# A change to a kernel

A Trainium2 kernel in Tile. Each change is traced through the code before it is run; then its result is given, and at the end why.

## The inputs

From the reference program:

~~~python
kernel_name = 'mk_conv_seq_d4_conv_nchw192_4d2840'
~~~

The reference program's inputs, by name, type and shape:

~~~text
x: float32 [4, 192, 64, 64]
L0_conv_gamma1: float32 [192]
L0_conv_beta1: float32 [192]
L0_conv_gamma2: float32 [192]
L0_conv_beta2: float32 [192]
L0_conv_temperature: float32 [6, 1, 1]
L0_conv_w_qkv: float32 [576, 192]
L0_conv_w_proj: float32 [192, 192]
L0_conv_w_p: float32 [18, 192, 3, 3]
L0_conv_b_p: float32 [18]
L0_conv_w_d: float32 [192, 192, 3, 3]
L0_conv_w_fc1: float32 [192, 768]
L0_conv_b_fc1: float32 [768]
L0_conv_w_fc2: float32 [768, 192]
L0_conv_b_fc2: float32 [192]
L1_conv_g_w: float32 [96, 192]
L1_conv_g_b: float32 [96]
L1_conv_theta_w: float32 [96, 192]
L1_conv_theta_b: float32 [96]
L1_conv_phi_w: float32 [96, 192]
L1_conv_phi_b: float32 [96]
L1_conv_W_w: float32 [192, 96]
L1_conv_W_b: float32 [192]
L2_conv_n1g: float32 [192]
L2_conv_n1b: float32 [192]
L2_conv_qkv_w: float32 [576, 192]
L2_conv_qkv_b: float32 [576]
L2_conv_temp: float32 [6, 1, 1]
L2_conv_rpb: float32 [225, 6]
L2_conv_proj_w: float32 [192, 192]
L2_conv_proj_b: float32 [192]
L2_conv_hft_w: float32 [192, 1, 3, 3]
L2_conv_hft_b: float32 [192]
L2_conv_n2g: float32 [192]
L2_conv_n2b: float32 [192]
L2_conv_fc1_w: float32 [768, 192]
L2_conv_fc1_b: float32 [768]
L2_conv_sgn_g: float32 [384]
L2_conv_sgn_b: float32 [384]
L2_conv_sg_w: float32 [384, 1, 3, 3]
L2_conv_sg_b: float32 [384]
L2_conv_fc2_w: float32 [192, 384]
L2_conv_fc2_b: float32 [192]
L3_conv_w1: float32 [48, 192]
L3_conv_gamma: float32 [48]
L3_conv_beta: float32 [48]
L3_conv_running_mean: float32 [48]
L3_conv_running_var: float32 [48]
L3_conv_w2: float32 [1728, 48]
L3_conv_b2: float32 [1728]
L3_conv_bias: float32 [192]
~~~

## The kernel

This version passes the check below. Parts that the changes do not touch are left out, as marked.

~~~python
from contextlib import ExitStack
import numpy as np
import concourse.bass as bass
import concourse.tile as tile
from concourse import mybir
from concourse.masks import make_identity
from concourse._compat import with_exitstack
F32 = mybir.dt.float32
I32 = mybir.dt.int32
AF = mybir.ActivationFunctionType
ALU = mybir.AluOpType
AX = mybir.AxisListType
PSUM = bass.MemoryType.PSUM
DRAM = bass.MemoryType.DRAM
B, C, H, W = 4, 192, 64, 64
HW = H * W
P = 96
NCH = 8
CN = HW // NCH
HEADS = 6
NEG = -1.0e30
WP = 66
NT = 33
XNW = WP * WP + 4
# ... lines 25 to 29 left out
QN, G, EXTRA = 256, 4, 2
NQ, NG = HW // QN, HW // 128 // G
WS, STRIDE, PAD = 8, 6, 3
NWIN = 11
SW = STRIDE * NWIN + 2
WG = 4
# ... lines 36 to 46 left out
GATE_PE, HFT_PE = (0, 1), (0, 1, 2, 3, 4)
@with_exitstack
def conv_seq_kernel(ctx: ExitStack, tc: tile.TileContext, a, out: bass.AP):
    nc = tc.nc
    big = ctx.enter_context(tc.tile_pool(name="big", bufs=2))
    wpool = ctx.enter_context(tc.tile_pool(name="weights", bufs=1))
    stats = ctx.enter_context(tc.tile_pool(name="stats", bufs=2))
    dram = ctx.enter_context(tc.tile_pool(name="tables", bufs=1, space=DRAM))
    def const(shape, name):
        return wpool.tile(shape, F32, tag=name, name=name)
    def load(name, shape, src):
        t = const(shape, name)
        nc.sync.dma_start(out=t, in_=src)
        return t
    n96 = sum(2 * n for _, n in _V96) + len(_V96_ONE)
    v96 = load("v96", [P, n96], a["v96"])
    V = {}
    at = 0
    for name, n in _V96:
        V[name] = v96[:, at : at + 2 * n].rearrange("p (k n) -> p k n", k=2)
        at += 2 * n
    for name in _V96_ONE:
        V[name] = v96[:, at : at + 1]
        at += 1
    n128 = sum(m * n for _, m, n in _V128)
    v128 = load("v128", [128, n128], a["v128"])
    at = 0
# ... lines 74 to 96 stand in the diff
        return t
    def thick(name, m, pool):
# ... lines 99 to 120 stand in the diff
    nc.sync.dma_start(out=qkvT[:P], in_=a["qkvT"].rearrange("(k p) n -> p k n", p=P))
    nc.sync.dma_start(out=qkvT[P : P + 1, 1, :], in_=a["qkvb"])
    bias = const([128, 3, 2, WS * WS], "bias")
    N1 = 2 * WS - 1
    with tc.tile_pool(name="rpb", bufs=1) as rp:
# ... lines 126 to 132 left out
        for e in range(HEADS):
            for ix in range(WS):
                rows = shifted[:, e, :].rearrange("p (r c) -> p r c", c=N1)[:, WS - 1 - ix : 2 * WS - 1 - ix, 0:WS]
# ... lines 136 to 166 left out
    def folded(name, gamma, beta, bias_):
        n = a[name].shape[1]
        to = dram.tile([P, 2, n], F32, tag=f"scaled_{name}", name=f"scaled_{name}")
        b2 = const([128, n // 128], f"bias_{name}")
        with tc.tile_pool(name="fold", bufs=1) as fp, tc.tile_pool(name="foldps", bufs=1, space=PSUM) as pp:
# ... lines 172 to 184 left out
    fc1_dram, fc1_bias = folded("fc1", V["l0_g2"], V["l0_b2"], V["l0_bfc1"])
    fc1b_dram, fc1b_bias = folded("fc1T", V["l2_n2g"], V["l2_n2b"], V["l2_fc1b"])
    with tc.tile_pool(name="foldq", bufs=1, space=PSUM) as pp:
# ... lines 188 to 198 left out
    def diagonals(name, w, m, taps, pool):
        p = w.shape[0]
        t = pool.tile([p, m, len(taps), p], F32, tag=f"diag_{name}", name=f"diag_{name}")
        for k in range(m):
            for j, tap in enumerate(taps):
                nc.gpsimd.tensor_scalar_mul(t[:, k, j, :], ident[:p, :p], w[:, k, tap : tap + 1])
        return t
    outb = const([P, 2], "outb")
    with tc.tile_pool(name="outb", bufs=1, space=PSUM) as pp:
# ... lines 208 to 212 left out
    with tc.tile_pool(name="zero", bufs=1) as zp:
        zero = zp.tile([128, 4 * C], F32, tag="zero", name="zero")
        nc.gpsimd.memset(zero, 0.0)
        for i in range(2):
            t = dram.tile([TROWS, 4 * C], F32, tag=f"table{i}", name=f"table{i}")
            first, last = 2 * WP + 2, WP + 1 + NT * 128
            nc.sync.dma_start(out=t[0:128], in_=zero)
            nc.sync.dma_start(out=t[128:first], in_=zero[: first - 128])
            nc.sync.dma_start(out=t[last : last + 128], in_=zero)
# ... lines 222 to 228 stand in the diff
        pv = ps.tile([128, 512], F32, tag=tag, name=f"pv_{name}", bufs=1)[:, 0:q]
        for k in range(m):
            for j in range(4):
# ... lines 232 to 236 left out
        nc.scalar.activation(r, pv, AF.Sqrt, bias=eps)
        nc.vector.reciprocal(r, r)
        return r
    def spread_quarters(r, n, p, ps, name):
        pb = ps.tile([128, 512], F32, tag="n", name=f"pb_{name}")[:p, :n]
        for j in range(4):
            nc.tensor.matmul(pb[:, bass.ts(j, n // 4)], lhsT=spread[:, j, :p], rhs=r, start=True, stop=True)
        return pb
    def layer_norm_steps(src, n, dst, sb, ps, name, affine=None, rows=None, tag="v", bufs=2):
        pm = ps.tile([128, 512], F32, tag="n", name=f"pm_{name}")[:P, :n]
# ... lines 247 to 252 stand in the diff
        yield
        r = inverse_deviation(sq, n, mean192, sb, ps, name, tag)
        yield
        pb = spread_quarters(r, n, P, ps, name)
        for k in range(2):
            of, to, r = d[:, k, :], dst[:, k] if rows else dst[:, k, :], pb
            if rows:
                of, r = (t.rearrange("p (r c) -> p r c", r=rows) for t in (of, r))
            if affine is None:
                nc.vector.tensor_tensor(to, of, r, ALU.mult)
# ... lines 263 to 274 stand in the diff
        idx = pool.tile([128, NT, 9], I32, name=f"idx_{b}", tag="idx")
        xn = big.tile([P, 2, XNW], F32, tag="x", name=f"xn_{b}")
        xnv = xn[:, :, 0 : WP * WP].rearrange("p k (r c) -> p k r c", r=WP)
        for k in range(2):
            nc.gpsimd.memset(xn[:, k, 0:MID], 0.0)
            nc.gpsimd.memset(xn[:, k, 65 * WP : XNW], 0.0)
            nc.gpsimd.memset(
                xn[:, k, 2 * WP - 1 : 65 * WP - 1].rearrange("p (r c) -> p r c", c=WP)[:, :, 0:2], 0.0
            )
            nc.gpsimd.memset(xnv[:, k, 64, 65:66], 0.0)
        with ExitStack() as s:
            sb = s.enter_context(tc.tile_pool(name="l0a", bufs=2))
            s1 = s.enter_context(tc.tile_pool(name="l0a1", bufs=1))
            ps = s.enter_context(tc.tile_pool(name="l0aps", bufs=2, space=PSUM))
            for i in range(NCH):
                xi = sb.tile([P, 2, CN], F32, tag="xi", name=f"xi_{b}_{i}")
                nc.sync.dma_start(out=xi, in_=given(b)[:, :, bass.ts(i, CN)])
                layer_norm(
# ... lines 293 to 298 stand in the diff
                for j in range(G):
                    t0 = (g * G + j) * 128 + MID
                    pt = ps.tile([128, C], F32, tag="tr", name=f"pt_{b}_{g}_{j}")
                    for k in range(2):
                        nc.tensor.transpose(pt[:, bass.ts(k, P)], xn[:, k, t0 : t0 + 128], ident[:P, :P])
                    nc.scalar.copy(tt[:, j, :], pt)
                for q in range(4):
                    e = g * G * 128 + (2 - q // 2) * WP + 2 - q % 2
# ... lines 307 to 342 left out
            nc.vector.tensor_scalar(pos, fr, -1.0, 1.0, ALU.mult, ALU.add)
            nc.vector.scalar_tensor_tensor(
                fl[:, :, 0:9], fl[:, :, 0:9], float(WP), fl[:, :, 9:18], ALU.mult, ALU.add
            )
            nc.vector.tensor_scalar(idx, fl[:, :, 0:9], float(MID), None, ALU.add)
        return pos, fr, idx
    def gather(b, s, at, m2):
# ... lines 350 to 355 stand in the diff
        hs = keep.tile([128, 15, C], F32, tag="hs", name=f"hs_{b}")
        count = 0
        for taps in TAPS:
            acc = [ps.tile([128, 512], F32, tag=f"h{h}", name=f"h{h}_{b}_{taps[0]}") for h in range(2)]
            for t in range(NT):
                e = t * 128 + MID
                xo = sb.tile([128, 2, C], F32, tag="xo", name=f"xo_{b}_{t}_{taps[0]}")
                if len(taps) == 2:
# ... lines 364 to 395 left out
        sb = s.enter_context(tc.tile_pool(name="l0c", bufs=1))
        pg = ps.tile([128, 512], F32, tag="h0", name=f"pg_{b}")[:P, 0 : 2 * C].rearrange("p (k o) -> p k o", k=2)
        for c in range(2):
            for m in range(14):
                rows = slice(0, 128 if m < 13 else 64)
# ... lines 401 to 405 left out
        ts = sb.tile([P, 2, C], F32, tag="ts", name=f"ts_{b}")
# ... lines 407 to 416 left out
        for c in range(2):
            pu = ps.tile([128, 512], F32, tag=f"h{c}", name=f"pu_{b}_{c}")[:P, 0 : 2 * C].rearrange("p (m c) -> p m c", m=2)
            for m, (w, split) in enumerate(((wkT, wk_long), (wvT, wv_long))):
                cols = bass.ts(c, P)
# ... lines 421 to 456 left out
        for h in range(2):
            nc.vector.tensor_scalar_mul(att[:, h, :], att[:, h, :], den[:, h : h + 1])
            pw = ps.tile([128, 512], F32, tag=f"h{h}", name=f"pw_{b}_{h}")[:P, 0:C]
            nc.tensor.matmul(pw, lhsT=att[:, h, :], rhs=wprojT[:, h, :], start=True, stop=True)
            nc.vector.tensor_scalar_mul(wc[:, h, :], pw, rv[:, h : h + 1])
            yield
        for k in range(2):
            pm = ps.tile([128, 512], F32, tag=f"h{k}", name=f"pm2_{b}_{k}")[:P, 0:C]
            for h in range(2):
                nc.tensor.matmul(
                    pm, lhsT=wv[:, h, bass.ts(k, P)], rhs=wc[:, h, :], start=h == 0, stop=h == 1
# ... lines 468 to 533 stand in the diff
            keep = s.enter_context(tc.tile_pool(name="l1", bufs=1))
            sb = s.enter_context(tc.tile_pool(name="l1a", bufs=2))
            ps = s.enter_context(tc.tile_pool(name="l1ps", bufs=2, space=PSUM))
            ps1 = s.enter_context(tc.tile_pool(name="l1ps1", bufs=1, space=PSUM))
            step = 0
            if beside is not None:
                beside = beside(s)
            sc = big.tile([128, NG, G, QN], F32, tag="x", name=f"sc_{b}")
            if beside is None:
                extra = NG
                se = big.tile([128, extra, G, QN], F32, tag="x", name=f"se_{b}")
            else:
                extra = EXTRA
                se = keep.tile([128, extra, G, QN], F32, name=f"se_{b}", tag="se")
            slots = [sc[:, g] for g in range(NG)] + [se[:, g] for g in range(extra)]
            xs, ths, tops = {}, {}, {}
            def slot(i, g):
# ... lines 551 to 557 stand in the diff
                ths[i] = sb.tile([P, QN], F32, tag="th", name=f"ths_{b}_{i}")
                nc.scalar.activation(ths[i], p, AF.Identity, bias=V["l1_thetab"])
            def score(i, g):
                p = ps.tile([128, G, QN], F32, tag="s", name=f"s_{b}_{i}_{g}")
                for t in range(G):
                    nc.tensor.matmul(p[:, t, :], lhsT=ph[:, bass.ts(G * g + t, 128)], rhs=ths[i], start=True, stop=True)
                to = slot(i, g)
                nc.scalar.copy(to, p)
# ... lines 566 to 588 left out
            def finish(i, y):
                rd = sb.tile([P + 1, QN], F32, tag="rd", name=f"rd_{b}_{i}")
                nc.vector.reciprocal(rd[P : P + 1, :], y[P : P + 1, :])
                pd = ps1.tile([P, QN], F32, tag="a", name=f"pd_{b}_{i}")
                nc.tensor.matmul(pd, lhsT=ones[P : P + 1, :P], rhs=rd[P : P + 1, :], start=True, stop=True)
                nc.vector.tensor_tensor(y[:P], y[:P], pd, ALU.mult)
                x = xs.pop(i)
                for h in range(2):
# ... lines 597 to 603 stand in the diff
                    i, g = divmod(k, NG)
                    if g == 0:
                        load(i)
# ... lines 607 to 634 left out
    def windows(b, oi, load_image):
        inside = slice(PAD, PAD + W)
        with ExitStack() as s:
            sb = s.enter_context(tc.tile_pool(name="l2a", bufs=2))
            s1 = s.enter_context(tc.tile_pool(name="l2a1", bufs=1))
            ps = s.enter_context(tc.tile_pool(name="l2aps", bufs=1, space=PSUM))
            ps2 = s.enter_context(tc.tile_pool(name="l2aps2", bufs=2, space=PSUM))
            sets = []
            for j in range(2):
                xs = s1.tile([P + 1, 2, WS, SW], F32, tag=f"xs{j}", name=f"xs{j}_{b}")
# ... lines 645 to 654 left out
            given, norms, xws, qws = {}, {}, {}, {}
            def new_rows(wr):
                top = STRIDE * wr - PAD
                r0, r1 = (PAD if wr == 0 else WS - STRIDE), min(WS, H - top)
                return r0, r1, top + r0
# ... lines 660 to 666 stand in the diff
                    norms[wr] = layer_norm_steps(
                        given.pop(wr), (r1 - r0) * W, sets[wr % 2][0][:P, :, r0:r1, inside], s1, ps, f"l2n1_{b}_{wr}",
                        rows=r1 - r0, tag="n", bufs=1,
                    )
                next(norms[wr], None)
            def shared(wr, i):
                to, of = sets[wr % 2][i], sets[1 - wr % 2][i]
                r1 = new_rows(wr)[1]
# ... lines 675 to 680 left out
            def project_rows(wr, h):
                xs, qs, ks = sets[wr % 2]
                r0, r1, _ = new_rows(wr)
                rows, n = slice(r0, r1), (r1 - r0) * W
# ... lines 685 to 708 left out
            def scores(wr, g):
                qw, ks = qws[wr], sets[wr % 2][2]
                p = ps.tile([128, 3, 512], F32, tag="s", name=f"s_{b}_{wr}_{g}")
                for w in range(WG):
                    of = min(WG * g + w, NWIN - 1)
                    for h in range(2):
                        for e in range(3):
                            rows = slice(32 * e, 32 * e + 32)
# ... lines 717 to 736 left out
                sums = sb.tile([128, WG // 2, HEADS], F32, tag="sums", name=f"es_{b}_{wr}_{g}")
# ... lines 738 to 783 left out
            def collect(wr):
# ... lines 785 to 789 left out
                if wr > 0:
                    prev = ots.pop(wr - 1)
                    for of in ((slice(0, P + HEADS), 0), (slice(0, P), 1)):
                        to = ot[of + (slice(0, WS - STRIDE),)]
                        nc.gpsimd.tensor_add(to, to, prev[of + (slice(STRIDE, WS),)])
            def ended(wr):
                top = STRIDE * wr - PAD
                last = top + STRIDE if wr < NWIN - 1 else H
# ... lines 798 to 810 left out
            def finish(wr, h):
                d0, d1, n, at = ended(wr)
# ... lines 813 to 822 left out
            load(0)
            load(1)
            with tc.manual_schedule():
                for wr in range(2):
                    for _ in range(3):
                        norm(wr)
                    shared(wr, 0)
                for h in range(2):
# ... lines 831 to 846 stand in the diff
                            if due is not None:
                                outputs(*due)
                                if g == 0 and pair == 0:
                                    collect(wr - 1)
                            due = ops
                            if g == 0 and wr + 1 < NWIN:
                                project_rows(wr + 1, pair)
                            if wr > 0 and g == 1 and pair == 0:
# ... lines 855 to 860 stand in the diff
                            for i in (1, 2):
                                shared(wr + 1, i)
                            queries(wr + 1)
                            inputs(wr + 1)
                        if g == 2 and wr + 2 < NWIN:
# ... lines 866 to 873 left out
    def strips(held):
        tiles = {}
        def get(i):
            if i not in tiles:
                t = tiles[i] = held[:, i % held.shape[1]]
                nc.gpsimd.memset(t[:, :, :, 0:1], 0.0)
                nc.gpsimd.memset(t[:, :, :, W + 1 : W + 2], 0.0)
                if i == 0:
                    nc.gpsimd.memset(t[:, :, 0, 1 : W + 1], 0.0)
                if i == NCH - 1:
                    nc.gpsimd.memset(t[:, :, 9, 1 : W + 1], 0.0)
            return tiles[i]
        def share(i):
            if i > 0:
                nc.gpsimd.tensor_copy(get(i - 1)[:, :, 9, 1 : W + 1], get(i)[:, :, 1, 1 : W + 1])
                nc.gpsimd.tensor_copy(get(i)[:, :, 0, 1 : W + 1], get(i - 1)[:, :, 8, 1 : W + 1])
        return get, share
    def depthwise(strip, w, k, diag, taps, acc, ps, name):
# ... lines 892 to 920 stand in the diff
                        )
                    nc.scalar.activation(pr[:, h, :], p, AF.Identity, bias=V["l2_projb"][:, h])
                sums = [pr.rearrange("p k n -> p (k n)").rearrange("p (r c) -> p r c", c=W)]
                for lev in range(3):
                    src = sums[-1]
                    nr, ncol = src.shape[1], src.shape[2]
                    pairs = src.rearrange("p (r e) c -> p e r c", e=2)
# ... lines 928 to 943 left out
                for k in range(2):
                    nc.scalar.activation(
                        t[:, k, 1:9, 1 : W + 1], pr[:, k, :].rearrange("p (r c) -> p r c", c=W), AF.Copy, scale=3.0
                    )
                    for e in range(2):
                        to = t[:, k, 1 + e : 9 : 2, 1 : W + 1].rearrange("p r (c f) -> p r c f", f=2)
                        mean = sums[1][:, 4 * k : 4 * k + 4, :]
                        nc.vector.tensor_tensor(to, to, mean.unsqueeze(3).to_broadcast([P, 4, 32, 2]), ALU.subtract)
                share(i)
# ... lines 953 to 984 stand in the diff
                        nc.tensor.matmul(
                            p, lhsT=fc1b[:, k, bass.ts(m, 128)], rhs=hn[:, k, :], start=k == 0, stop=k == 1
                        )
                    nc.scalar.activation(
                        (z1 if m < 3 else z2)[:, m % 3, :], p, AF.Gelu, bias=fc1b_bias[:, m : m + 1]
                    )
            def gate(i):
                z2 = z2s.pop(i)
# ... lines 993 to 1002 left out
                for m in range(3):
                    nc.scalar.activation(
                        t[:, m, 1:9, 1 : W + 1], z2[:, m, :].rearrange("p (r c) -> p r c", c=W), AF.Identity,
                        bias=V["l2_sgnb"][:, m], scale=V["l2_sgng"][:, m],
                    )
                share(i)
            def narrow(i):
                cols = bass.ts(i, CN)
# ... lines 1011 to 1017 stand in the diff
                for h in range(2):
                    p = ps.tile([128, CN], F32, tag="h", name=f"f2_{b}_{i}_{h}")[:P]
                    for m in range(3):
                        nc.tensor.matmul(p, lhsT=fc2b[:, m, bass.ts(h, P)], rhs=z1[:, m, :], start=m == 0, stop=m == 2)
                    nc.vector.scalar_tensor_tensor(
                        x[:, h, cols], p, V["l2_fc2b"][:, h], x[:, h, cols], ALU.add, ALU.add,
                        accum_out=sums[:, h, i : i + 1],
# ... lines 1025 to 1050 stand in the diff
            t = s1.tile([48, 2], F32, name=f"t_{b}", tag="t")
            nc.scalar.activation(t[:, 1:2], rvar, AF.Sqrt, bias=eps[:48])
            nc.vector.reciprocal(t[:, 1:2], t[:, 1:2])
# ... lines 1054 to 1060 stand in the diff
                        pw[:, h, tap : tap + 1], lhsT=w2T[:, tap, bass.ts(h, P)], rhs=t[:, 0:1], start=True, stop=True
                    )
            w = s1.tile([P, 2, 4], F32, name=f"w3_{b}", tag="w")
            nc.vector.tensor_tensor(w, pw, V["l3_b2"][:, :, 0:4], ALU.add)
            xv = x.rearrange("p k (r c) -> p k r c", c=W)
            dst = out[b].rearrange("(k p) h w -> p k (h w)", p=P)
            R = 16
            for i in range(H // R):
# ... lines 1069 to 1071 left out
                for k in range(2):
                    src = xv[:, k, R * i : R * i + R]
                    up = xv[:, k, R * i - 1 + a0 : R * i + R - 1]
                    nc.vector.tensor_scalar(
                        ov[:, k, :, 1:W], src[:, :, 0 : W - 1], w[:, k, 3:4], V["l3_bias"][:, k], ALU.mult, ALU.add
                    )
                    nc.vector.tensor_copy(ov[:, k, :, 0:1], V["l3_bias"][:, k].unsqueeze(1).to_broadcast([P, R, 1]))
                    for tap, to, of in (
                        (1, ov[:, k, a0:, :], up),
                        (0, ov[:, k, a0:, 1:W], up[:, :, 0 : W - 1]),
                        (2, ov[:, k, a0:, 0 : W - 1], up[:, :, 1:W]),
# ... lines 1083 to 1088 stand in the diff
            done = 0
            def go(step):
                nonlocal done
                upto = GATHER_STEPS + 1 if step is None else GATHER_STEPS * step // (NQ * NG)
                while done < upto:
                    done += 1
# ... lines 1095 to 1100 stand in the diff
        sb = s.enter_context(tc.tile_pool(name="l0first", bufs=1))
        m2 = stats.tile([P, 2, C], F32, tag="m2", name="m2_0")
# ... lines 1103 to 1131 stand in the diff
    return np.concatenate([v[0], v[1]], axis=1)
def _arrays(i):
    T = lambda v: np.ascontiguousarray(v.T)
    vec = {
        "l0_g1": i["L0_conv_gamma1"], "l0_b1": i["L0_conv_beta1"], "l0_g2": i["L0_conv_gamma2"],
        "l0_b2": i["L0_conv_beta2"], "l0_bfc2": i["L0_conv_b_fc2"],
# ... lines 1138 to 1151 left out
    tap = np.arange(9)
    p0 = np.concatenate(
# ... lines 1154 to 1191 left out
~~~

## The check

Each version is built for the chip and then run in the instruction-level simulator with its race detector on. The run must end, and the outputs must be finite and agree with the reference within bounds. A version can fail by a data race, a semaphore race, a deadlock, NaN or inf, wrong values, a read of memory that it has not written, or a refusal by the build. The simulator fills memory that was never written with NaN and refuses most reads of bytes that still belong to an earlier tile. Tile gives a tile its slot at its first write; tiles of one tag take their slots in the order in which the code first writes them, while other ready work may be reordered; a deadlock over slots is found when the kernel is built.

## Change 1, to the kernel above

~~~diff
--- before.py
+++ after.py
@@ -74,23 +74,8 @@
     for name, m, n in _V128:
         V[name] = v128[:, at : at + m * n].rearrange("p (m n) -> p m n", m=m)
         at += m * n
-    wp = const([P, 2, 9, 32], "wp")
-    nc.vector.memset(wp, 0.0)
-    for k in range(2):
-        nc.sync.dma_start(out=wp[:, k, :, 0:18], in_=a["wp"][P * k : P * k + P])
-    bp = const([128, 1], "bp")
-    nc.vector.memset(bp, 0.0)
-    for q in range(4):
-        nc.sync.dma_start(out=bp[32 * q : 32 * q + 18, :], in_=a["bp"])
-    p0 = load("p0", [128, NT, 18], a["p0"])
     def halves(name, pool=None):
-        n = a[name].shape[1]
-        src = a[name].rearrange("(k p) n -> p k n", p=P)
-        if pool is None:
-            return load(name, [P, 2, n], src)
-        t = pool.tile([P, 2, n], F32, tag=name, name=name)
-        nc.sync.dma_start(out=t, in_=src)
-        return t
+        return halves_of(name, a[name].rearrange("(k p) n -> p k n", p=P), pool or wpool)
     def halves_of(name, src, pool):
         t = pool.tile(list(src.shape), F32, tag=name, name=name)
         nc.sync.dma_start(out=t, in_=src)
@@ -99,22 +84,6 @@
         t = pool.tile([128, m, a[name].shape[1]], F32, tag=name, name=name)
         nc.sync.dma_start(out=t, in_=a[name].rearrange("(m p) n -> p m n", p=128))
         return t
-    wkT = halves("wkT")
-    def long(name):
-        n = a[name].shape[1]
-        lo, hi = const([128, n], f"{name}_lo"), const([128, n], f"{name}_hi")
-        nc.sync.dma_start(out=lo, in_=a[name][64:C])
-        nc.sync.dma_start(out=hi[64:128], in_=a[name][0:64])
-        return lo, hi
-    wk_long, wv_long = long("wkT"), long("wvT")
-    wd = const([128, 14, C], "wd")
-    nc.sync.dma_start(out=wd[:, 0:14:3, :], in_=a["wd"][0:128, 0:9:2, :])
-    nc.sync.dma_start(out=wd[0:64, 1:14:3, :], in_=a["wd"][128:C, 0:9:2, :])
-    nc.sync.dma_start(out=wd[64:128, 1:12:3, :], in_=a["wd"][0:64, 1:9:2, :])
-    nc.sync.dma_start(out=wd[:, 2:12:3, :], in_=a["wd"][64:C, 1:9:2, :])
-    wvT = halves("wvT")
-    wv = halves("wv")
-    wprojT = halves("wprojT")
     thetaT, phiT, gT = halves("thetaT"), halves("phiT"), halves("gT")
     wW = load("wW", [P, C], a["wW"])
     qkvT = const([P + 1, 2, 3 * C], "qkvT")
@@ -222,7 +191,7 @@
             nc.sync.dma_start(out=t[last + 128 : TROWS], in_=zero[: TROWS - last - 128])
             tables.append(t)
     xn_drams = [dram.tile([P, 2, XNW], F32, tag=f"xnd{i}", name=f"xnd{i}") for i in range(2)]
-    x_dram = dram.tile([P, 2, HW], F32, tag="xd", name="xd")
+    x_drams = [dram.tile([P, 2, HW], F32, tag=f"xd{i}", name=f"xd{i}") for i in range(2)]
     def inverse_deviation(sq, n, mean, sb, ps, name, tag):
         p, m, _ = sq.shape
         q = n // 4
@@ -247,6 +216,7 @@
         for k in range(2):
             nc.tensor.matmul(pm, lhsT=mean192, rhs=src[:, k, :], start=k == 0, stop=k == 1)
         d = sb.tile([P, 2, 512], F32, tag="ln_d", name=f"d_{name}", bufs=bufs)[:, :, :n]
+        dst = d if dst is None else dst
         nc.vector.tensor_tensor(d, src, pm.unsqueeze(1).to_broadcast([P, 2, n]), ALU.subtract)
         sq = sb.tile([P, 2, 512], F32, tag="ln_sq", name=f"sq_{name}")[:, :, :n]
         nc.scalar.activation(sq, d, AF.Square)
@@ -263,12 +233,17 @@
             else:
                 nc.vector.tensor_tensor(of, of, r, ALU.mult)
                 nc.scalar.activation(to, of, AF.Identity, bias=affine[1][:, k], scale=affine[0][:, k])
+        return dst
     def layer_norm(*args, **kw):
-        for _ in layer_norm_steps(*args, **kw):
-            pass
+        steps = layer_norm_steps(*args, **kw)
+        while True:
+            try:
+                next(steps)
+            except StopIteration as end:
+                return end.value
     def given(b):
         return a["x"][b].rearrange("(k p) h w -> p k (h w)", p=P)
-    def offsets(b, pool):
+    def offsets(b, pool, beside=None):
         table = tables[b % len(tables)]
         pos = pool.tile([128, NT, 18], F32, name=f"pos_{b}", tag="pos")
         fr = pool.tile([128, NT, 18], F32, name=f"fr_{b}", tag="fr")
@@ -293,6 +268,18 @@
                     xi, CN, xnv[:, :, 1 + 8 * i : 9 + 8 * i, 1:65], sb, ps, f"l0_{b}_{i}",
                     affine=(V["l0_g1"], V["l0_b1"]), rows=8,
                 )
+                if beside is not None:
+                    beside()
+            wp = s1.tile([P, 2, 9, 32], F32, tag="wp", name=f"wp_{b}")
+            nc.gpsimd.memset(wp, 0.0)
+            for k in range(2):
+                nc.sync.dma_start(out=wp[:, k, :, 0:18], in_=a["wp"][P * k : P * k + P])
+            bp = s1.tile([128, 1], F32, tag="bp", name=f"bp_{b}")
+            nc.gpsimd.memset(bp, 0.0)
+            for q in range(4):
+                nc.sync.dma_start(out=bp[32 * q : 32 * q + 18, :], in_=a["bp"])
+            p0 = s1.tile([128, NT, 18], F32, tag="p0", name=f"p0_{b}")
+            nc.sync.dma_start(out=p0, in_=a["p0"])
             G, T = 11, 3
             for g in range(NT // G):
                 tt = sb.tile([128, G, C], F32, tag="tt", name=f"tt_{b}_{g}")
@@ -350,6 +337,19 @@
         table = tables[b % len(tables)]
         pos, fr, idx = at
         keep = s.enter_context(tc.tile_pool(name="l0k", bufs=1))
+        wkT, wvT, wv, wprojT = (halves(n, keep) for n in ("wkT", "wvT", "wv", "wprojT"))
+        def long(name):
+            n = a[name].shape[1]
+            lo, hi = (keep.tile([128, n], F32, tag=f"{name}_{i}", name=f"{name}_{i}_{b}") for i in range(2))
+            nc.sync.dma_start(out=lo, in_=a[name][64:C])
+            nc.sync.dma_start(out=hi[64:128], in_=a[name][0:64])
+            return lo, hi
+        wk_long, wv_long = long("wkT"), long("wvT")
+        wd = keep.tile([128, 14, C], F32, tag="wd", name=f"wd_{b}")
+        nc.sync.dma_start(out=wd[:, 0:14:3, :], in_=a["wd"][0:128, 0:9:2, :])
+        nc.sync.dma_start(out=wd[0:64, 1:14:3, :], in_=a["wd"][128:C, 0:9:2, :])
+        nc.sync.dma_start(out=wd[64:128, 1:12:3, :], in_=a["wd"][0:64, 1:9:2, :])
+        nc.sync.dma_start(out=wd[:, 2:12:3, :], in_=a["wd"][64:C, 1:9:2, :])
         sb = s.enter_context(tc.tile_pool(name="l0b", bufs=3))
         ps = s.enter_context(tc.tile_pool(name="l0bps", bufs=1, space=PSUM))
         ring = big.tile([128, RING, 2, 2, C], F32, tag="x", name=f"ring_{b}")
@@ -468,66 +468,74 @@
                 )
             nc.scalar.copy(m2[:, k, :], pm)
             yield
-    def mlp0(b, m2, pool):
-        ph = pool.tile([P, HW], F32, name=f"ph_{b}", tag="ph")
-        gx = pool.tile([128, HW // 128, P + 1], F32, name=f"gx_{b}", tag="gx")
+    def mlp0(b, m2, pool, sb, ps):
+        fc1, fc2 = halves_of("fc1", fc1_dram, pool), thick("fc2", 6, pool)
+        xs, hns = {}, {}
+        def load(i):
+            x = pool.tile([P, 2, CN], F32, tag="x", name=f"xa_{b}_{i}", bufs=2)
+            nc.sync.dma_start(out=x, in_=given(b)[:, :, bass.ts(i, CN)])
+            xn = pool.tile([P, 2, 8, WP], F32, tag="xn", name=f"xb_{b}_{i}", bufs=2)
+            r = (1 + 8 * i) * WP
+            nc.sync.dma_start(out=xn.rearrange("p k r c -> p k (r c)"), in_=xn_drams[b % 2][:, :, r : r + 8 * WP])
+            xs[i] = x, xn
+        def attend(i):
+            x, xn = xs[i]
+            for h in range(2):
+                p = ps.tile([128, CN], F32, tag="h", name=f"o_{b}_{i}_{h}")[:P]
+                for k in range(2):
+                    nc.tensor.matmul(
+                        p.rearrange("p (r c) -> p r c", c=W), lhsT=m2[:, k, bass.ts(h, P)], rhs=xn[:, k, :, 1:65],
+                        start=k == 0, stop=k == 1,
+                    )
+                nc.vector.tensor_tensor(x[:, h, :], x[:, h, :], p, ALU.add)
+            hns[i] = layer_norm(x, CN, None, sb, ps, f"l0m_{b}_{i}")
+        load(0)
+        attend(0)
+        yield 6.0
+        for i in range(NCH):
+            x, _ = xs[i]
+            if i + 1 < NCH:
+                load(i + 1)
+                attend(i + 1)
+                yield 6.0
+            hn = hns.pop(i)
+            gl = pool.tile([128, 6, CN], F32, tag="gl", name=f"gl_{b}_{i}")
+            for m in range(6):
+                p = ps.tile([128, CN], F32, tag="h", name=f"h_{b}_{i}_{m}")
+                for k in range(2):
+                    nc.tensor.matmul(p, lhsT=fc1[:, k, bass.ts(m, 128)], rhs=hn[:, k, :], start=k == 0, stop=k == 1)
+                nc.scalar.activation(gl[:, m, :], p, AF.Gelu, bias=fc1_bias[:, m : m + 1])
+                if m == 2:
+                    yield 5.1
+            yield 5.1
+            for h in range(2):
+                p = ps.tile([128, CN], F32, tag="h", name=f"o2_{b}_{i}_{h}")[:P]
+                for m in range(6):
+                    nc.tensor.matmul(p, lhsT=fc2[:, m, bass.ts(h, P)], rhs=gl[:, m, :], start=m == 0, stop=m == 5)
+                nc.vector.scalar_tensor_tensor(x[:, h, :], p, V["l0_bfc2"][:, h], x[:, h, :], ALU.add, ALU.add)
+                if h == 0:
+                    yield 5.1
+            nc.sync.dma_start(out=x_drams[b % 2][:, :, bass.ts(i, CN)], in_=x)
+            del xs[i]
+            yield 5.1
+    def keys(b, ph, gx, sb, ps):
         nc.gpsimd.memset(gx[:, :, P : P + 1], 1.0)
-        with ExitStack() as s:
-            w = s.enter_context(tc.tile_pool(name="l0w", bufs=1))
-            sb = s.enter_context(tc.tile_pool(name="l0d", bufs=2))
-            ps = s.enter_context(tc.tile_pool(name="l0dps", bufs=2, space=PSUM))
-            fc1, fc2 = halves_of("fc1", fc1_dram, w), thick("fc2", 6, w)
-            gls = big.tile([128, 2, 6, CN], F32, tag="x", name=f"gl_{b}")
-            def before(i):
-                x = sb.tile([P, 2, CN], F32, tag="x", name=f"xa_{b}_{i}", bufs=3)
-                nc.sync.dma_start(out=x, in_=given(b)[:, :, bass.ts(i, CN)])
-                xn = sb.tile([P, 2, 8, WP], F32, tag="xn", name=f"xb_{b}_{i}")
-                r = (1 + 8 * i) * WP
-                nc.sync.dma_start(out=xn.rearrange("p k r c -> p k (r c)"), in_=xn_drams[b % 2][:, :, r : r + 8 * WP])
-                for h in range(2):
-                    p = ps.tile([P, 8, 64], F32, tag="o", name=f"o_{b}_{i}_{h}")
-                    for k in range(2):
-                        nc.tensor.matmul(
-                            p, lhsT=m2[:, k, bass.ts(h, P)], rhs=xn[:, k, :, 1:65], start=k == 0, stop=k == 1
-                        )
-                    nc.vector.tensor_tensor(x[:, h, :], x[:, h, :], p.rearrange("p r c -> p (r c)"), ALU.add)
-                hn = sb.tile([P, 2, CN], F32, tag="hn", name=f"hn_{b}_{i}")
-                layer_norm(x, CN, hn, sb, ps, f"l0m_{b}_{i}")
-                return x, hn
-            following = before(0)
-            for i in range(NCH):
-                cols = bass.ts(i, CN)
-                x, hn = following
-                if i + 1 < NCH:
-                    following = before(i + 1)
-                gl = gls[:, i % 2]
-                for m in range(6):
-                    p = ps.tile([128, CN], F32, tag="h", name=f"h_{b}_{i}_{m}", bufs=3)
-                    for k in range(2):
-                        nc.tensor.matmul(
-                            p, lhsT=fc1[:, k, bass.ts(m, 128)], rhs=hn[:, k, :], start=k == 0, stop=k == 1
-                        )
-                    nc.scalar.activation(gl[:, m, :], p, AF.Gelu, bias=fc1_bias[:, m : m + 1])
-                for h in range(2):
-                    p = ps.tile([P, 8, 64], F32, tag="o", name=f"o2_{b}_{i}_{h}").rearrange("p r c -> p (r c)")
-                    for m in range(6):
-                        nc.tensor.matmul(
-                            p, lhsT=fc2[:, m, bass.ts(h, P)], rhs=gl[:, m, :], start=m == 0, stop=m == 5
-                        )
-                    nc.vector.scalar_tensor_tensor(x[:, h, :], p, V["l0_bfc2"][:, h], x[:, h, :], ALU.add, ALU.add)
-                nc.sync.dma_start(out=x_dram[:, :, cols], in_=x)
-                p = ps.tile([P, CN], F32, tag="o", name=f"tp_{b}_{i}")
+        for i in range(NCH):
+            cols = bass.ts(i, CN)
+            x = sb.tile([P, 2, CN], F32, tag="x", name=f"xk_{b}_{i}")
+            nc.sync.dma_start(out=x, in_=x_drams[b % 2][:, :, cols])
+            p = ps.tile([128, CN], F32, tag="k", name=f"tp_{b}_{i}")[:P]
+            for k in range(2):
+                nc.tensor.matmul(p, lhsT=phiT[:, k, :], rhs=x[:, k, :], start=k == 0, stop=k == 1)
+            nc.scalar.activation(ph[:, cols], p, AF.Identity, bias=V["l1_phib"])
+            p = ps.tile([128, CN], F32, tag="k", name=f"g_{b}_{i}")[:, : 4 * P].rearrange("p (j c) -> p j c", j=4)
+            for j in range(4):
                 for k in range(2):
-                    nc.tensor.matmul(p, lhsT=phiT[:, k, :], rhs=x[:, k, :], start=k == 0, stop=k == 1)
-                nc.scalar.activation(ph[:, cols], p, AF.Identity, bias=V["l1_phib"])
-                p = ps.tile([128, 4, P], F32, tag="h", name=f"g_{b}_{i}", bufs=3)
-                for j in range(4):
-                    for k in range(2):
-                        nc.tensor.matmul(
-                            p[:, j, :], lhsT=x[:, k, bass.ts(j, 128)], rhs=gT[:, k, :], start=k == 0, stop=k == 1
-                        )
-                nc.vector.tensor_copy(gx[:, bass.ts(i, 4), 0:P], p)
-        return ph, gx
+                    nc.tensor.matmul(
+                        p[:, j, :], lhsT=x[:, k, bass.ts(j, 128)], rhs=gT[:, k, :], start=k == 0, stop=k == 1
+                    )
+            nc.vector.tensor_copy(gx[:, bass.ts(i, 4), 0:P], p)
+            yield
     def layer1(b, kv, beside):
         ph, gx = kv
         with ExitStack() as s:
@@ -551,7 +559,7 @@
                 return slots[(i * NG + g) % len(slots)]
             def load(i):
                 x = xs[i] = sb.tile([P, 2, QN], F32, tag="x", name=f"xc_{b}_{i}", bufs=4)
-                nc.sync.dma_start(out=x, in_=x_dram[:, :, bass.ts(i, QN)])
+                nc.sync.dma_start(out=x, in_=x_drams[b % 2][:, :, bass.ts(i, QN)])
                 p = ps1.tile([P, QN], F32, tag="a", name=f"th_{b}_{i}")
                 for k in range(2):
                     nc.tensor.matmul(p, lhsT=thetaT[:, k, :], rhs=x[:, k, :], start=k == 0, stop=k == 1)
@@ -597,7 +605,7 @@
                     p = ps1.tile([P, QN], F32, tag="a", name=f"wy_{b}_{i}_{h}")
                     nc.tensor.matmul(p, lhsT=wW[:, bass.ts(h, P)], rhs=y[:P], start=True, stop=True)
                     nc.vector.scalar_tensor_tensor(x[:, h, :], p, outb[:, h : h + 1], x[:, h, :], ALU.add, ALU.add)
-                nc.sync.dma_start(out=x_dram[:, :, bass.ts(i, QN)], in_=x)
+                nc.sync.dma_start(out=x_drams[b % 2][:, :, bass.ts(i, QN)], in_=x)
             mbs, ahead, ends = {}, len(slots), []
             def next_scores(k):
                 if k < NQ * NG:
@@ -660,7 +668,7 @@
             def load(wr):
                 r0, r1, at = new_rows(wr)
                 t = given[wr] = sb.tile([P, 2, 512], F32, tag="xr", name=f"xr_{b}_{wr}")[:, :, 0 : (r1 - r0) * W]
-                nc.sync.dma_start(out=t, in_=x_dram[:, :, at * W : (at + r1 - r0) * W])
+                nc.sync.dma_start(out=t, in_=x_drams[b % 2][:, :, at * W : (at + r1 - r0) * W])
             def norm(wr):
                 r0, r1, _ = new_rows(wr)
                 if wr not in norms:
@@ -831,16 +839,19 @@
                     project_rows(0, h)
                 queries(0)
                 inputs(0)
+                load(2)
                 ex = exponentials(0, 0, scores(0, 0))
                 due = None
                 for wr in range(NWIN):
                     for g in range(groups):
                         nxt = (wr, g + 1) if g + 1 < groups else (wr + 1, 0)
+                        if wr + 2 < NWIN and g == 0:
+                            norm(wr + 2)
                         if nxt[0] < NWIN:
                             sc = scores(*nxt)
-                        if wr + 2 < NWIN:
-                            if g == 0:
-                                load(wr + 2)
+                        if wr + 3 < NWIN and g == 1:
+                            load(wr + 3)
+                        if wr + 2 < NWIN and g == 2:
                             norm(wr + 2)
                         for pair in range(WG // 2):
                             ops = turned(wr, g, pair, ex)
@@ -855,6 +866,8 @@
                                 inverses(wr - 1)
                             if wr > 0 and g == 2:
                                 finish(wr - 1, pair)
+                        if wr + 2 < NWIN and g == 1:
+                            norm(wr + 2)
                         if nxt[0] < NWIN:
                             ex = exponentials(*nxt, sc)
                         if g == 0 and wr + 1 < NWIN:
@@ -892,29 +905,34 @@
         parts = strip.shape[0]
         def src(tap):
             return strip[:, k, tap // 3 : tap // 3 + 8, tap % 3 : tap % 3 + W]
-        p = ps.tile([128, CN], F32, tag="t", name=name)[:parts]
-        for j, tap in enumerate(taps):
-            nc.tensor.matmul(p, lhsT=diag[:, k, j, :], rhs=src(tap), start=j == 0, stop=j == len(taps) - 1)
-        p, to = (t.rearrange("p (r c) -> p r c", c=W) for t in (p, acc))
-        last = p
+        to = acc.rearrange("p (r c) -> p r c", c=W)
+        last = None
+        if taps:
+            p = ps.tile([128, CN], F32, tag="t", name=name)[:parts]
+            for j, tap in enumerate(taps):
+                nc.tensor.matmul(p, lhsT=diag[:, k, j, :], rhs=src(tap), start=j == 0, stop=j == len(taps) - 1)
+            last = p.rearrange("p (r c) -> p r c", c=W)
         for tap in range(9):
-            if tap not in taps:
+            if tap in taps:
+                continue
+            if last is None:
+                nc.vector.tensor_scalar_mul(to, src(tap), w[:, k, tap : tap + 1])
+            else:
                 nc.vector.scalar_tensor_tensor(to, src(tap), w[:, k, tap : tap + 1], last, ALU.mult, ALU.add)
-                last = to
-    def project(b, x, oi):
+            last = to
+    def project(b, x, oi, ps, taps):
         with ExitStack() as s:
             sb = s.enter_context(tc.tile_pool(name="l2b", bufs=2))
-            ps = s.enter_context(tc.tile_pool(name="l2bps", bufs=2, space=PSUM))
             s1 = s.enter_context(tc.tile_pool(name="l2b1", bufs=1))
             projT = halves("projT", s1)
-            hft_diag = diagonals("hft", V["l2_hftw"], 2, HFT_PE, s1)
+            hft_diag = diagonals("hft", V["l2_hftw"], 2, taps, s1) if taps else None
             get, share = strips(s1.tile([P, 3, 2, 10, W + 2], F32, tag="hft", name=f"hft_{b}"))
             prs = {}
             def first(i):
                 pr = sb.tile([P, 2, CN], F32, tag="pr", name=f"pr_{b}_{i}", bufs=3)
                 prs[i] = pr
                 for h in range(2):
-                    p = ps.tile([P, CN], F32, tag="p", name=f"pp_{b}_{i}_{h}")
+                    p = ps.tile([128, CN], F32, tag="h", name=f"pp_{b}_{i}_{h}")[:P]
                     for k in range(2):
                         nc.tensor.matmul(
                             p, lhsT=projT[:, k, bass.ts(h, P)], rhs=oi[:, k, bass.ts(i, CN)], start=k == 0, stop=k == 1
@@ -953,32 +971,31 @@
             def second(i):
                 acc = sb.tile([P, 2, CN], F32, tag="acc", name=f"ha_{b}_{i}")
                 for k in range(2):
-                    depthwise(get(i), V["l2_hftw"], k, hft_diag, HFT_PE, acc[:, k, :], ps, f"ht_{b}_{i}_{k}")
+                    depthwise(get(i), V["l2_hftw"], k, hft_diag, taps, acc[:, k, :], ps, f"ht_{b}_{i}_{k}")
                     nc.scalar.activation(acc[:, k, :], acc[:, k, :], AF.Sigmoid, bias=V["l2_hftb"][:, k])
                 cols = bass.ts(i, CN)
                 nc.vector.tensor_tensor(acc, acc, prs.pop(i), ALU.mult)
                 nc.vector.tensor_tensor(x[:, :, cols], x[:, :, cols], acc, ALU.add)
             for i in range(NCH):
                 first(i)
+                yield 4.0
                 if i > 0:
                     second(i - 1)
+                    yield 11.0
             second(NCH - 1)
-    def mlp(b, x, sums):
+            yield 11.0
+    def mlp(b, x, sums, sb, ps, taps):
         with ExitStack() as s:
-            sb = s.enter_context(tc.tile_pool(name="l2c", bufs=2))
             s1 = s.enter_context(tc.tile_pool(name="l2c1", bufs=1))
-            ps = s.enter_context(tc.tile_pool(name="l2cps", bufs=2, space=PSUM))
             fc1b, fc2b = halves_of("fc1T", fc1b_dram, s1), thick("fc2T", 3, s1)
-            gate_diag = diagonals("gate", V["l2_sgw"], 3, GATE_PE, s1)
+            gate_diag = diagonals("gate", V["l2_sgw"], 3, taps, s1) if taps else None
             get, share = strips(big.tile([128, 4, 3, 10, W + 2], F32, tag="x", name=f"gate_{b}"))
             z1s, z2s = {}, {}
             def norm(i):
-                hn = sb.tile([P, 2, CN], F32, tag="hn", name=f"hn2_{b}_{i}")
-                layer_norm(x[:, :, bass.ts(i, CN)], CN, hn, sb, ps, f"l2n2_{b}_{i}")
-                return hn
+                return layer_norm(x[:, :, bass.ts(i, CN)], CN, None, sb, ps, f"l2n2_{b}_{i}")
             def widen(i, hn):
-                z1 = z1s[i] = sb.tile([128, 3, CN], F32, tag="z1", name=f"z1_{b}_{i}", bufs=3)
-                z2 = z2s[i] = sb.tile([128, 3, CN], F32, tag="z2", name=f"z2_{b}_{i}")
+                z1 = z1s[i] = s1.tile([128, 3, CN], F32, tag="z1", name=f"z1_{b}_{i}", bufs=2)
+                z2 = z2s[i] = s1.tile([128, 3, CN], F32, tag="z2", name=f"z2_{b}_{i}", bufs=2)
                 for m in (3, 4, 5, 0, 1, 2):
                     p = ps.tile([128, CN], F32, tag="h", name=f"h2_{b}_{i}_{m}")
                     for k in range(2):
@@ -1011,7 +1028,7 @@
                 z1 = z1s.pop(i)
                 for m in range(3):
                     acc = s1.tile([128, CN], F32, tag="acc", name=f"ga_{b}_{i}_{m}", bufs=2)
-                    depthwise(get(i), V["l2_sgw"], m, gate_diag, GATE_PE, acc, ps, f"gt_{b}_{i}_{m}")
+                    depthwise(get(i), V["l2_sgw"], m, gate_diag, taps, acc, ps, f"gt_{b}_{i}_{m}")
                     nc.vector.scalar_tensor_tensor(
                         z1[:, m, :], acc, V["l2_sgb"][:, m], z1[:, m, :], ALU.add, ALU.mult
                     )
@@ -1025,26 +1042,28 @@
                     )
             hn = norm(0)
             for i in range(NCH + 2):
+                if i > 1:
+                    narrow(i - 2)
+                    yield 18.0
                 if i < NCH:
                     widen(i, hn)
+                    yield -10.0
                 if i + 1 < NCH:
                     hn = norm(i + 1)
                 if i < NCH:
                     gate(i)
-                if i > 1:
-                    narrow(i - 2)
-    def layer3(b, x, sums):
+                    yield 1.0
+    def layer3(b, x, sums, ps):
         with ExitStack() as s:
             sb = s.enter_context(tc.tile_pool(name="l3", bufs=2))
             s1 = s.enter_context(tc.tile_pool(name="l31", bufs=1))
-            ps = s.enter_context(tc.tile_pool(name="l3ps", bufs=1, space=PSUM))
             w1T = halves("w1T", s1)
             w2T = s1.tile([48, 4, C], F32, tag="w2T", name=f"w2T_{b}")
             nc.sync.dma_start(out=w2T, in_=a["w2T"][:, 0:4, :])
             mean = s1.tile([P, 2], F32, name=f"mean_{b}", tag="mean")
             nc.vector.tensor_reduce(mean, sums, AX.X, ALU.add)
             nc.vector.tensor_scalar_mul(mean, mean, 1.0 / HW)
-            p = ps.tile([48, 1], F32, tag="t", name=f"pt_{b}")
+            p = ps.tile([128, CN], F32, tag="h", name=f"pt_{b}")[:48, 0:1]
             for k in range(2):
                 nc.tensor.matmul(p, lhsT=w1T[:, k, :], rhs=mean[:, k : k + 1], start=k == 0, stop=k == 1)
             gamma, beta, rmean, rvar = (v48[:, i : i + 1] for i in range(4))
@@ -1054,7 +1073,7 @@
             nc.vector.tensor_tensor(t[:, 0:1], p, rmean, ALU.subtract)
             nc.vector.tensor_scalar(t[:, 0:1], t[:, 0:1], gamma, t[:, 1:2], ALU.mult, ALU.mult)
             nc.vector.tensor_scalar(t[:, 0:1], t[:, 0:1], beta, 0.0, ALU.add, ALU.max)
-            pw = ps.tile([P, 2, 4], F32, tag="w", name=f"pw3_{b}")
+            pw = ps.tile([128, CN], F32, tag="h", name=f"pw3_{b}")[:P, 0:8].rearrange("p (h t) -> p h t", h=2)
             for h in range(2):
                 for tap in range(4):
                     nc.tensor.matmul(
@@ -1083,6 +1102,29 @@
                     ):
                         nc.vector.scalar_tensor_tensor(to, of, w[:, k, tap : tap + 1], to, ALU.mult, ALU.add)
                 nc.sync.dma_start(out=dst[:, :, bass.ts(i, R * W)], in_=o)
+                yield 10.0
+    def rest(b, x, oi, sums, m2):
+        with ExitStack() as s:
+            alone = m2 is None
+            sb = s.enter_context(tc.tile_pool(name="norms", bufs=1))
+            ps = s.enter_context(tc.tile_pool(name="restps", bufs=2, space=PSUM))
+            wide = s.enter_context(tc.tile_pool(name="restps2", bufs=3 if alone else 5, space=PSUM))
+            psums = Psums({"n": ps, "v": ps, "t": ps, "h": wide})
+            other = iter(())
+            if not alone:
+                other = mlp0(b + 1, m2, s.enter_context(tc.tile_pool(name="l0d", bufs=1)), sb, psums)
+            credit = 0.0
+            def main():
+                yield from project(b, x, oi.pop(), psums, HFT_PE if alone else ())
+                yield from mlp(b, x, sums, sb, psums, GATE_PE if alone else ())
+                yield from layer3(b, x, sums, psums)
+            for part in main():
+                credit += part
+                while credit > 0:
+                    took = next(other, None)
+                    credit = credit - took if took else 0.0
+            for _ in other:
+                pass
     def weave(b, at, m2):
         def begin(s):
             parts = gather(b, s, at, m2)
@@ -1095,6 +1137,11 @@
                     next(parts, None)
             return go
         return begin
+    class Psums:
+        def __init__(self, pools):
+            self.pools = pools
+        def tile(self, *args, tag, **kw):
+            return self.pools[tag].tile(*args, tag=tag, **kw)
     begun = ExitStack()
     second = begun.enter_context(tc.tile_pool(name="l0second", bufs=1))
     with ExitStack() as s:
@@ -1103,29 +1150,43 @@
         for _ in gather(0, s, offsets(0, sb), m2):
             pass
         at = offsets(1, second)
+    with ExitStack() as s:
+        sb, pool = (s.enter_context(tc.tile_pool(name=n, bufs=1)) for n in ("norms0", "l0d0"))
+        ps = s.enter_context(tc.tile_pool(name="l0dps", bufs=2, space=PSUM))
+        wide = s.enter_context(tc.tile_pool(name="l0dps2", bufs=5, space=PSUM))
+        for _ in mlp0(0, m2, pool, sb, Psums({"n": ps, "v": ps, "h": wide})):
+            pass
     for b in range(B):
         with ExitStack() as s:
             sb = s.enter_context(tc.tile_pool(name="l1x", bufs=1))
-            kv = mlp0(b, m2, sb)
-            beside = None
+            ph = sb.tile([P, HW], F32, name=f"ph_{b}", tag="ph")
+            gx = sb.tile([128, HW // 128, P + 1], F32, name=f"gx_{b}", tag="gx")
+            beside, m2 = None, None
             if b + 1 < B:
-                if b > 0:
-                    at = offsets(b + 1, sb)
                 m2 = stats.tile([P, 2, C], F32, tag="m2", name=f"m2_{b + 1}")
+            with ExitStack() as s2:
+                making = keys(
+                    b, ph, gx, s2.enter_context(tc.tile_pool(name="l1k", bufs=2)),
+                    s2.enter_context(tc.tile_pool(name="l1kps", bufs=2, space=PSUM)),
+                )
+                if 0 < b < B - 1:
+                    at = offsets(b + 1, sb, lambda: next(making, None))
+                for _ in making:
+                    pass
+            if b + 1 < B:
                 beside = weave(b + 1, at, m2)
-            layer1(b, kv, beside)
+            layer1(b, (ph, gx), beside)
         begun.close()
         sums = stats.tile([P, 2, NCH], F32, tag="sums", name=f"sums_{b}")
         x = big.tile([P, 2, HW], F32, tag="x", name=f"x_{b}")
         def load_image():
             for q in range(NCH):
-                nc.sync.dma_start(out=x[:, :, bass.ts(q, CN)], in_=x_dram[:, :, bass.ts(q, CN)])
+                nc.sync.dma_start(out=x[:, :, bass.ts(q, CN)], in_=x_drams[b % 2][:, :, bass.ts(q, CN)])
         oi = big.tile([P, 2, HW], F32, tag="x", name=f"oi_{b}")
         windows(b, oi, load_image)
-        project(b, x, oi)
+        held = [oi]
         del oi
-        mlp(b, x, sums)
-        layer3(b, x, sums)
+        rest(b, x, held, sums, m2)
         del x
 def _halves(v):
     v = v.reshape(2, P, -1)
~~~

### Trace

1. Hunks in order.
- `wp`, `bp`, `p0` move from `wpool` into `offsets` (pool `l0a1`). `wkT`, `wvT`, `wv`, `wprojT`, the long halves and `wd` move into `gather` (pool `l0k`). `halves` now goes through `halves_of`.
- `x_dram` becomes two tables, `x_drams[b % 2]`.
- `layer_norm_steps` accepts `dst=None`, meaning the result stays in `d` (tag `ln_d`). `layer_norm` returns it.
- `offsets` gains `beside`.
- `mlp0` becomes a generator with costs. `keys` is split off (PSUM tag `k`).
- `windows`: `load` and `norm` calls move.
- `depthwise` accepts empty `taps`. `project`, `mlp` and `layer3` become generators over a shared `ps`, `mlp` over a shared `sb` too.
- `rest` interleaves them with `mlp0(b + 1)`. `Psums` routes PSUM tags. The main loop is rebuilt.

2. Moved weights: who writes each before its first read? `wp`, `bp` and `p0` are memset or loaded inside `offsets`, ahead of its second loop. `lo` and `hi` keep the partition ranges they had. `wd` keeps its four DMAs. `halves` calls `halves_of`, bound before the first call on `thetaT`. All names are written first.

3. `x_drams`: does `mlp0(b + 1)` overwrite what image b still needs? During `rest(b)` it writes `x_drams[(b + 1) % 2]`. Image b's loads use the other parity. `keys` and `layer1` of b read `[b % 2]`, written by `mlp0(b)` before. Closed by the index.

4. `windows`: is a `given` row popped before it is loaded? `load(2)` precedes the loop, and `norm(2)` comes at `wr = 0, g = 0`. `load(3)` comes at `g = 1`, before `norm(3)` at `wr = 1, g = 0`. Last: `load(10)` at `wr = 7`, `norm(10)` at `wr = 8`. Tag `xr` has two slots, and at most the current row and the next are held. Three generator advances per row remain (g = 0, after the pairs at g = 1, g = 2). Closed.

5. `depthwise` with `taps = ()`: `last` is None at tap 0, so `tensor_scalar_mul(to, src(0), ...)` writes `acc` first, and the other eight accumulate on `to`. `diag` None is never touched. Closed.

6. PSUM in `rest`, with one-bank tiles. Not alone: `n` 2, `v` 1 (`bufs=1` in `inverse_deviation`), `h` 5, and `t` never allocated, for 8. Alone: 2 + 1 + 2 + 3 = 8. The standalone `mlp0(0)`: 2 + 1 + 5 = 8. The Trainium skill's PSUM page gives 8 banks per partition, so these fit exactly. For `keys` beside `offsets`, the later PSUM tags of `offsets` are left out, so that sum cannot be formed.

7. `mlp0` on its own: do two `ln_d` slots suffice? `pool norms0` has `bufs=1`, but `d` passes `bufs=bufs` with default 2. With A_i for `hns[i]`: `attend(1)` writes A_1 while A_0 is live. A_2 is written in `attend(2)`, after all six `h_{b}_0_m` matmuls read A_0. Never more than two. Closed for the standalone run.

8. In `rest`, `sb` (pool `norms`) is handed both to `mlp0(b + 1, m2, ..., sb, psums)` and to `mlp(b, x, sums, psums, ...)` through `yield from mlp(b, x, sums, psums, ...)` as printed. Signature: `def mlp(b, x, sums, sb, ps, taps)`. The call gives `b, x, sums, psums, GATE_PE if alone else ()`: five arguments for six parameters.

9. Step 8 needs a check against the bodies. The printed call reads `yield from mlp(b, x, sums, sb, psums, GATE_PE if alone else ())`, so `sb` is in the list and the arity is six. Step 8's misquote is withdrawn; its other claim stands. Both generators allocate `ln_d` from `norms`, two slots shared.

10. Can three `ln_d` tiles be live with no slot to free? `mlp` starts with `hn = norm(0)`, call it M_0, and then `widen(0, hn)` at once, with no yield between. The position of `mlp0(1)` then follows from costs. `project` yields 4 for i = 0, then 4 and 11 for i = 1..7, then 11: 4 + 105 + 11 = 120. `mlp0` yields 6, then per i: 6, 5.1, 5.1, 5.1, 5.1 = 26.4. All are positive, so `mlp0` stops at the first prefix sum not below 120. First trips: credit 4 takes 6, leaving -2. Middle: after i = 0..3 the prefix is 6 + 105.6 = 111.6, reached at total 109. Last yield: credit -2.6 + 11 = 8.4; takes 6 (`load(5)`, `attend(5)`), leaving 2.4; takes 5.1 (m = 0..2 of i = 4), leaving -2.7. It stops at `if m == 2: yield 5.1` with i = 4.

11. State when M_0 is to be written: A_4 still has its reads for m = 3, 4, 5 ahead. A_5, written in `attend(5)`, has all its reads ahead. Both slots are held. The write `nc.vector.tensor_tensor(d, src, pm..., ALU.subtract)` of M_0 needs A_4 released.

12. Could the scheduler pull A_4's remaining matmuls ahead? They write `h_1_4_3` to `h_1_4_5`, tag `h`, pool `wide`. In code order, `widen(0, hn)` comes first and opens six tiles of that same tag (`h2_0_0_m`), each first written by a matmul with `rhs=hn[:, k, :]`, which is M_0. `h` tiles are first written in code order, so `h_1_4_3` waits for `h2_0_0_3`. The circle: M_0 waits for A_4's release, that for `h_1_4_3`, that for the `h2` tiles, those for M_0. The five `h` slots do not help, since order and not count blocks. No other line frees A_4 or A_5: A_5 is read only after A_4. The cycle closes.

13. Remaining places, briefly. `gl` in one slot, `x` in two and `xn` in two follow release order inside `mlp0`. `layer3` uses `h` tiles whose inputs are ready. In `mlp` at later i, a yield of 18 lies between `norm(i + 1)` and `widen(i + 1)`, which lets `mlp0` move; the first trip has none.

14. Weighing: table parity, moved weights and PSUM counts hold where they can be counted. The first `rest` call (b = 0, `m2` set) has a fixed cost arithmetic that puts three live results on two `ln_d` slots, with the release queued behind its own waiter on tag `h`. It does not depend on timing. The forecast is a slot deadlock found at build; the uncertainty is an unseen space limit met earlier.

Verdict before the run: it deadlocks (chance of passing: 8 in 100).

### Result

The version deadlocked.

~~~text
DeadlockException: Deadlock detected!
Tile xn_2_18015 (needed by I-18016, InstMemset from kernel.py::254) is waiting for a slot of tag 'x' of pool 'big' (bufs=2); all of that tag's slots are held by gate_0_16632, x_0_11660.
Tile xa_1_6_17168 (needed by I-17169, InstDMACopy from kernel.py::476) is waiting for a slot of tag 'x' of pool 'l0d' (bufs=2); all of that tag's slots are held by xa_1_4_16407, xa_1_5_16572.
Tile d_l2n2_0_0_16636 (needed by I-16637, InstTensorTensor from kernel.py::220) is waiting for a slot of tag 'ln_d' of pool 'norms' (bufs=2); all of that tag's slots are held by d_l0m_1_4_16422, d_l0m_1_5_16587.
If the tiles on a line above must be live at the same time, raise bufs= for their tag or give some of them another tag.
  line 1249, in kernel: with tile.TileContext(nc) as tc:
~~~

## Trying a fix

Steps 10 to 12 found it: `d_l2n2_0_0` waits for `ln_d` slots held by `d_l0m_1_4` and `d_l0m_1_5`, whose reads are queued behind it. The `xa_1_6` and `xn_2` lines follow from that. `mlp0` must hold one norm, so `attend(i + 1)` moves behind the fc1 matmuls.

~~~diff
--- before.py
+++ after.py
@@ -497,6 +497,4 @@
             if i + 1 < NCH:
                 load(i + 1)
-                attend(i + 1)
-                yield 6.0
             hn = hns.pop(i)
             gl = pool.tile([128, 6, CN], F32, tag="gl", name=f"gl_{b}_{i}")
@@ -509,4 +507,7 @@
                     yield 5.1
             yield 5.1
+            if i + 1 < NCH:
+                attend(i + 1)
+                yield 6.0
             for h in range(2):
                 p = ps.tile([128, CN], F32, tag="h", name=f"o2_{b}_{i}_{h}")[:P]
~~~

At each `attend(i + 1)` all six fc1 pairs have been issued on the old norm, so `mlp0` keeps one `ln_d` tile and `mlp` the other. `norm(i + 1)` likewise follows `widen(i)`. The two `x` and two `xn` slots still cover the early load, and no byte of SBUF or PSUM is added. What remains is a second fault hidden by this one, in left-out lines or at the later images. Chance of passing: 85 in 100.

The patched version passed the check.

The run confirms that one norm held by `mlp0` and one by `mlp` fit the two `ln_d` slots; the patched version was not run on a chip. The patch cures the fault for the check. It gives up issuing `attend(i + 1)` ahead of strip i's fc1 matmuls. "`mlp0` must hold one norm" is too strong: a third slot, or a tag of its own, would also serve the count.

## Why change 1 failed

The rule that decides the case is in the check's description: tiles of one tag are first written in the order in which the code writes them. A wait on one shared tag, `ln_d`, cannot end if the reads that would end it lie behind the waiter's own readers on another shared tag, `h`.

In the kernel before change 1, `mlp0` finished before `mlp` began, each with its own pools and an `hn` tile.

On a chip. The build stops while the instructions are being ordered, so no program exists and nothing reaches a chip.

The trace in hindsight. The forecast was right, and by the right cause. Steps 10 to 12 decided it, and a recount of their sums agrees.

Step 8 is false: "five arguments for six parameters". The printed call passes six: `b, x, sums, sb, psums, GATE_PE if alone else ()`. Step 9 withdrew it.

Step 13 claims too much for the yield of 18. The first one, before `widen(2)`, only raises the credit from -20.7 to -2.7, so `mlp0` does not move there; it would first move at the next one, where the credit reaches 6.3. The forecast does not rest on this.

The order of `h` tiles in step 12 is not in the message, but the rule is in the check's text. Step 6 left one sum open, over PSUM tags of `offsets` that are left out. The patched version keeps those lines and passes, so the doubt over a space limit in step 14 is settled.

To carry over. When two interleaved generators are given one pool, count for each shared tag the tiles both hold live at every switch point. Then check whether the reads that free them come later in code order, on another shared tag, than the waiter's own.
